# A change to a kernel

A Trainium2 kernel in raw Bass. Each change is traced through the code before it is run; then its result is given, and at the end why.

## The inputs

The reference program's inputs, by name, type and shape:

~~~text
x: float32 [8, 1024, 256]
adj: float32 [8, 1024, 1024]
nodemask: float32 [8, 1024]
L0_gnn_Wqk: float32 [256, 512]
L0_gnn_Wv: float32 [256, 256]
L1_gnn_Wq: float32 [256, 256]
L1_gnn_bq: float32 [256]
L1_gnn_Wk: float32 [256, 256]
L1_gnn_bk: float32 [256]
L1_gnn_Wv: float32 [256, 256]
L1_gnn_bv: float32 [256]
L1_gnn_Wo: float32 [256, 256]
L1_gnn_bo: float32 [256]
L2_gnn_W1: float32 [512, 256]
L2_gnn_b1: float32 [512]
L2_gnn_gamma: float32 [512]
L2_gnn_beta: float32 [512]
L2_gnn_W2: float32 [256, 512]
L2_gnn_b2: float32 [256]
L3_gnn_Wq_w: float32 [256, 256]
L3_gnn_Wq_b: float32 [256]
L3_gnn_Wk_w: float32 [256, 256]
L3_gnn_Wk_b: float32 [256]
L3_gnn_Wv_w: float32 [256, 256]
L3_gnn_Wv_b: float32 [256]
~~~

## The kernel

This version passes the check below. Parts that the changes do not touch are left out, as marked.

~~~python
from contextlib import ExitStack
import concourse.bass as bass
from concourse import mybir
F32 = mybir.dt.float32
F32R = mybir.dt.float32r
ALU = mybir.AluOpType
ACT = mybir.ActivationFunctionType
AX = mybir.AxisListType
P = 128
HALF = 512
EPS = 1e-5
LOWEST = -3.0e38
TINY = 1.2e-38
HEAD_ORDER = (3, 7, 0, 4, 1, 5, 2, 6)
class Signal:
    def __init__(self, sem, per):
        self.sem, self.per = sem, per
    def __call__(self, b, n):
        return self.sem, b * self.per + n
def build_program(nc, x_in, adj_in, adjT_in, mask_in, wqkT0, wv0, w1attn, bq1, bk1, bv1, bo1,
                  w1T, b1, gamma, beta, w2T, b2, w3attn, bq3, bk3, bv3, out):
    B, N, D = x_in.shape
    NT = N // P
    DT = D // P
    NH = N // HALF
    TPH = HALF // P
    HID = w1T.shape[1]
    FT = HID // P
    HEADS = 8
    HD = D // HEADS
    HPG = P // HD
    GROUPS = HEADS // HPG
    UNITS = NT * HEADS
    BOTH = 6
    PTS = 8
    ZS = 3
    ORDER = HEAD_ORDER
    SCORE_SCALE = 2.0 * float(HD) ** -0.5
    W_SCALE = 1.0 / float(D) ** 0.5
    ctx = ExitStack()
    with ctx:
        def sb(name, shape, dt=F32, scope=ctx):
            return scope.enter_context(nc.sbuf_tensor(name, shape, dt))
        def signal(name, per):
            return Signal(ctx.enter_context(nc.semaphore(name)), per)
        adjT = sb("adjT", [P, NT, N])
        x = sb("x", [P, NT, D])
        ident = sb("ident", [P, P])
        ones = sb("ones", [P, P])
# ... lines 50 to 59 left out
        pick = sb("pick", [P, 4, P], F32R)
# ... lines 61 to 78 left out
        be = sb("be", [P, 2, NT])
# ... lines 80 to 82 left out
        def region(*layouts):
            got = []
            for i, layout in enumerate(layouts):
                with ExitStack() as scope:
                    got.append([sb(n if i == 0 else f"{n}_{i}", s, d, scope) for n, s, d in layout])
            sizes = [sum(_bytes(s) for _, s, _ in layout) for layout in layouts]
            sb(f"region_{layouts[0][0][0]}", [P, max(sizes) // 4])
            return got
        def _bytes(shape):
            n = 4
            for s in shape[1:]:
                n *= s
            return n
        (adj0, adj2) = region([("adjN", [P, NT, N], F32)],
                              [("H", [P, NT, N], F32R)])
        (adjN,), (H,) = adj0, adj2
        HW = D + 2
# ... lines 100 to 111 left out
        qS, kS = a1
        _, HT, Uh, Ul, A2T = a2
        _, _, t3T, v3, _, W3, W3v, M3 = a3
        wqk0s, betaB, w3s, bqk, gammaB, bvB, bv1c = asetup
        (p1a, p1b, p2, p2a, p2v, p3, p2c) = region(
            [("khi", [P, GROUPS, N], F32R), ("klo", [P, GROUPS, N], F32R),
             ("qhi", [P, GROUPS, N], F32R), ("qlo", [P, GROUPS, N], F32R), ("hT1", [P, DT, N], F32),
             ("W1", [P, 3, DT, D], F32)],
            [("PT", [P, PTS, NT, P], F32), ("Z", [P, ZS, N], F32), ("rs", [P, HEADS, HD], F32), ("Rs", [P, GROUPS, P], F32)],
            [("h2", [P, NT, HID], F32), ("h2T", [P, FT, N], F32)],
            [("hh", [P, NT, HW], F32R), ("hl", [P, NT, D], F32R), ("wB", [P, N], F32), ("junk", [P, N], F32)],
            [("Vh", [P, NT, D], F32R), ("Vl", [P, NT, D], F32R)],
            [("P3", [P, NH, NT, HALF], F32), ("E3", [P, 2, HALF], F32)],
            [("padc", [P, NH, NT, HALF], F32), ("shiftB", [P, 2, D], F32),
             ("b1B", [P, HID], F32)],
        )
        khi, klo, qhi, qlo, hT1, W1 = p1a
        PT, Z, rs, Rs = p1b
        h2, h2T = p2
        hh, hl, wB, junk = p2a
        Vh, Vl = p2v
        P3, E3 = p3
        _, shiftB, b1B = p2c
# ... lines 135 to 140 left out
        Wq1, Wk1, Wv1 = (W1[:, i] for i in range(3))
        ps = ctx.enter_context(nc.psum_tensor("ps", [P, 8, HALF], F32))
# ... lines 143 to 149 left out
        waited_pool = signal("waited_pool", 0)
        waited_sp = signal("waited_sp", 0)
        adj_in_s = signal("adj_in_s", 16)
        x_in_s = signal("x_in_s", 32)
        out_s = signal("out_s", 16)
        x_free = signal("x_free", 1)
        kS_in = [signal(f"kS_in{j}", 64) for j in range(HPG - 1)]
        qS_in = [[signal(f"qS_in{s}{j}", 64) for j in range(HPG - 1)] for s in range(NH)]
        last_ps = signal("last_ps", 2 * GROUPS * NH)
        lasts = signal("lasts", 2 * GROUPS * NH)
        w2_in = signal("w2_in", 48)
        wB_in = signal("wB_in", 16)
        w3_in = signal("w3_in", 48)
# ... lines 163 to 183 left out
        V_ps = signal("V_ps", NT)
        x0s = signal("x0s", NT)
        xbo = signal("xbo", 1)
        v_ps = signal("v_ps", NT)
        vs = signal("vs", NT)
        kq_ps = signal("kq_ps", 2 * GROUPS * NH)
        hi_s = signal("hi_s", 2 * GROUPS * NH)
        lo_s = signal("lo_s", 2 * GROUPS * NH)
# ... lines 192 to 196 left out
        PT_act = signal("PT_act", UNITS + UNITS // BOTH)
        PT_dve = signal("PT_dve", UNITS - UNITS // BOTH)
        pv_ps = signal("pv_ps", NT * GROUPS)
# ... lines 200 to 253 left out
        NW = 7 + 6 + 4
        def stand(engine, waited):
            engine.sem_inc(waited.sem, 1)
        INVERT, SPREAD, COPY, WEIGH, NORMALISE, PROJECT, ADD = 4, 5, 6, 6, 9, 10, 11
        PARTS = (NT // 2, NT // 2)
        STEPS = UNITS + HEADS + 2
        def group_due(u, lag):
            g, rest = divmod(u - lag, HPG)
            return g if rest == 0 and 0 <= g < NT * GROUPS else None
        def tile_due(u, lag):
            g = group_due(u, lag)
            return g // GROUPS if g is not None and g % GROUPS == GROUPS - 1 else None
        TBANKS = 3
        turns = []
# ... lines 268 to 272 left out
        def turn_bank(use):
            return 4 + turns.index(use) % TBANKS
        def sums_at(t):
            return (7, GROUPS * P) if t < NT - 1 else (0, 0)
        def out_bank(t):
            return turn_bank((t, "out")) if t < NT - 1 else 3
        def evacuates_both(u):
            return u % BOTH == BOTH - 1
        def by_act(u):
            return u + 1 + (u + 1) // BOTH
        def by_dve(u):
            return u + 1 - (u + 1) // BOTH
        KQ = ((0, 0, 0), (0, 0, 1), (0, 1, 0), (1, 0, 0), (1, 0, 1), (0, 1, 1), (1, 1, 0), (1, 1, 1))
        K_DONE, Q0_DONE = 5, 6
        H2T_AT = TPH + 2
        def last_of(n):
            return n // (GROUPS * NH), n // NH % GROUPS, n % NH
        def bank(t):
            return (4 + t) % NT
        def agg_bank(t):
            return t if t < 2 else 6 + t % 2
        def after(l, s):
            return NH * l + s + 1
        def rows(t):
            return slice(t * P, (t + 1) * P)
        def half(n):
            return slice(n * HALF, (n + 1) * HALF)
        def stacked(engine, b, u):
            if u == 0:
                for j in range(HPG - 1):
                    engine.wait_ge(*kS_in[j](b, 64))
            if u == PTS // 2:
                for s in range(NH):
                    for j in range(HPG - 1):
                        engine.wait_ge(*qS_in[s][j](b, 64))
        def heads_of(t):
            return t[:, :].rearrange("p (a n) -> p a n", n=P)
        block = ctx.enter_context(nc.Block())
        @block.sync
        def _(sp):
            def load(dst, src):
                sp.dma_start(dst, src).then_inc(weights_in.sem, 16)
# ... lines 315 to 326 left out
            def load_x(b):
                sp.dma_start(xn[:], x_in[bass.ds(b, 1)].rearrange("o (t p) d -> p (o t) d", p=P)).then_inc(x_in_s.sem, 16)
                sp.dma_start(mask[:], mask_in[bass.ds(b, 1)].rearrange("o p t -> p (o t)")).then_inc(x_in_s.sem, 16)
            def load_adj(b):
                sp.dma_start(adjN[:], adj_in[bass.ds(b, 1)].rearrange("o (t p) n -> p (o t) n", p=P)).then_inc(adj_in_s.sem, 16)
            def load_w1():
                for i in range(3):
                    sp.dma_start(W1[:, i], w1attn[i].rearrange("(t p) d -> p t d", p=P)).then_inc(w1_in.sem, 16)
            def load_adjT(b):
                sp.dma_start(adjT[:], adjT_in[bass.ds(b, 1)].rearrange("o (t p) n -> p (o t) n", p=P)).then_inc(adjT_in_s.sem, 16)
# ... lines 337 to 342 left out
            def batch(b, last):
                def stack(dst, parts, j, cols, done):
                    for r, src in enumerate(parts):
                        to = dst[HD * r:HD * r + HD].rearrange("p (g j) n -> p g j n", j=HPG)[:, :, j, cols]
                        sp.dma_start(to.bitcast(F32), src[HD * j:HD * j + HD, :, cols].bitcast(F32)).then_inc(done.sem, 16)
                sp.wait_ge(*lo_s(b, K_DONE))
                stand(sp, waited_sp)
                for j in range(HPG - 1):
                    stack(kS, (khi, khi, klo, klo), j, slice(0, N), kS_in[j])
                    if j == 0:
                        sp.wait_ge(*lo_s(b, Q0_DONE))
                        stand(sp, waited_sp)
                    stack(qS, (qhi, qlo, qhi, qlo), j, half(0), qS_in[0][j])
                sp.wait_ge(*lo_s(b, 2 * GROUPS * NH))
                stand(sp, waited_sp)
                for j in range(HPG - 1):
                    stack(qS, (qhi, qlo, qhi, qlo), j, half(1), qS_in[1][j])
                sp.wait_ge(*ctxs(b, NT))
                stand(sp, waited_sp)
                if not last:
                    load_w1()
                sp.dma_start(W1h[:], w1T.rearrange("(t p) d -> p t d", p=P)).then_inc(w2_in.sem, 16)
                sp.dma_start(W2g[:], w2T.rearrange("(t p) d -> p t d", p=P)).then_inc(w2_in.sem, 16)
                sp.dma_start(b1B[:], b1.partition_broadcast(P)).then_inc(w2_in.sem, 16)
                sp.dma_start(wB[:], adj_in[bass.ds(b, 1)][0, 0].partition_broadcast(P)).then_inc(wB_in.sem, 16)
                sp.wait_ge(*a3_ps(b, NT))
                stand(sp, waited_sp)
                for i, w in enumerate(w3attn):
                    sp.dma_start(W3v[:, :, 0:D] if i == 2 else W3[:, i], w.rearrange("(t p) d -> p t d", p=P)).then_inc(w3_in.sem, 16)
                if not last:
                    load_x(b + 1)
# ... lines 374 to 395 left out
            def norm_scale(b, l, *halves):
                for s in halves or range(NH):
                    of = slice(TPH * s, TPH * (s + 1))
                    pool.wait_ge(*mvs(b, TPH * after(l, s)))
                    stand(pool, waited_pool)
                    pool.tensor_scalar(ve[:, of], mv[:, of, 1], EPS, 1.0, ALU.add, ALU.mult).then_inc(ves.sem, 1)
                    pool.wait_ge(*ves(b, after(l, s)))
                    pool.tensor_tensor(rstd[:, of], ve[:, of], mhalf[:, of], ALU.pow).then_inc(rstds.sem, 1)
# ... lines 404 to 407 left out
                def negate_max(u):
                    pool.wait_ge(*zs(b, u + 1))
                    pool.tensor_tensor(nm[:, u:u + 1], nm[:, u:u + 1], minus[:], ALU.mult).then_inc(nms.sem, 1)
                def spread_sums(t):
                    pool.wait_ge(*invs(b, t + 1))
                    if t:
                        pool.wait_ge(*R_ps(b, t))
                    stand(pool, waited_pool)
                    pool.tensor_scalar(rs[:], sm[:, HEADS * t:HEADS * t + HEADS].unsqueeze(2).broadcast_to([P, HEADS, HD]),
                                       1.0, None, ALU.mult).then_inc(rss.sem, 1)
                def incidence(t, of):
                    done = pool.tensor_scalar(H[:, t, of], adjN[:, t, of], 0.0, 0.0, ALU.is_equal, ALU.is_equal)
                    if of.stop == N:
                        done.then_inc(Hs.sem, 1)
# ... lines 422 to 453 left out
        def _(dve):
# ... lines 455 to 476 left out
            def statistics(b, l, t, src):
                dve.bn_stats(stats[:, t], src).then_inc(stat.sem, 1)
            def aggregate(b, l, t):
                dve.wait_ge(*stat(b, NT * l + t + 1))
                stand(dve, waited_dve)
                dve.bn_aggr(mv[:, t], stats[:, t]).then_inc(mvs.sem, 1)
            def shift(b, l, s):
                of = slice(TPH * s, TPH * (s + 1))
                dve.wait_ge(*rstds(b, after(l, s)))
                dve.wait_ge(*mvs(b, TPH * after(l, s)))
                dve.scalar_tensor_tensor(nmr[:, of], mv[:, of, 0], -1.0, rstd[:, of], ALU.mult, ALU.mult).then_inc(nmrs.sem, 1)
            def norm0(b, t):
                if t == 0:
                    dve.wait_ge(*x_in_s(b, 32))
                if t < NT:
                    statistics(b, 0, t, xn[:, t])
                if 1 <= t <= NT:
                    aggregate(b, 0, t - 1)
                if t in (TPH + 2, NT + 2):
                    shift(b, 0, (t - 3) // TPH)
            def mask_h(b, t):
                dve.wait_ge(*hs(b, t + 1))
                dve.tensor_scalar(mh[:, t], h[:, t, 0:D], mask[:, t:t + 1], None, ALU.mult).then_inc(mhs.sem, 1)
            def hT_copies(b, n, s):
                for c in range(DT):
                    k = n * 2 * DT + s * DT + c
                    dve.wait_ge(*hT_ps(b, k + 1))
                    dve.tensor_copy((hT, hT1, hT)[n][:, c, half(s)], ps[:, 4 + 2 * s + c]).then_inc(hTs.sem, 1)
            def batch(b, last):
                def lower(lo, hi, t, upper_done, done):
                    dve.wait_ge(*upper_done(b, t + 1))
                    dve.scalar_tensor_tensor(lo[:, t], ps[:, bank(t), 0:D], be[:, 1, t:t + 1], hi[:, t].bitcast(F32),
                                             ALU.mult, ALU.subtract).then_inc(done.sem, 1)
# ... lines 510 to 532 left out
                def residual0(t):
                    dve.wait_ge(*V_ps(b, t // 2 * 2 + 2))
                    dve.scalar_tensor_tensor(x[:, t], ps[:, t // 2, (t % 2) * D:(t % 2 + 1) * D], sw[:, 3, t:t + 1],
                                             xn[:, t], ALU.mult, ALU.add).then_inc(x0s.sem, 1)
                def statistics1(t):
                    dve.wait_ge(*x0s(b, t + 1))
                    statistics(b, 1, t, x[:, t])
# ... lines 540 to 550 left out
                        shift(b, 1, 0)
                hT_copies(b, 1, 0)
                shift(b, 1, 1)
                def copy_v(s):
                    for t in range(TPH * s, TPH * (s + 1)):
                        dve.wait_ge(*v_ps(b, t + 1))
                        dve.tensor_copy(v[:, t], ps[:, 4 + t % 4, 0:D]).then_inc(vs.sem, 1)
                for n in range(2 * GROUPS * NH):
                    s, w, g = KQ[n]
                    bias, hi, lo = ((bk1c, khi, klo), (bq1c, qhi, qlo))[w]
                    if n == GROUPS:
                        hT_copies(b, 1, 1)
                    dve.wait_ge(*hi_s(b, n + 1))
                    dve.scalar_tensor_tensor(lo[:, g, half(s)], ps[:, n % 4], bias[:, g:g + 1],
                                             hi[:, g, half(s)].bitcast(F32), ALU.add, ALU.subtract).then_inc(lo_s.sem, 1)
                copy_v(0)
                copy_v(1)
                dve.wait_ge(*adj_in_s(b, 16))
                def evacuate(u):
                    if evacuates_both(u):
                        return
                    bank = turn_bank((u, 1))
                    stacked(dve, b, u)
                    dve.wait_ge(*T_ps(b, 2 * u + 2))
                    if u >= PTS:
                        dve.wait_ge(*pv_ps(b, (u - PTS) // HPG + 1))
                    dve.tensor_copy(PT[:, u % PTS, NT // 2:NT], heads_of(ps[:, bank])).then_inc(PT_dve.sem, 1)
                def inverse_sums(t):
                    of = slice(HEADS * t, HEADS * t + HEADS)
                    dve.wait_ge(*exps(b, HEADS * (t + 1)))
                    dve.reciprocal(sm[:, of], sm[:, of]).then_inc(invs.sem, 1)
                def normalise(t):
                    dve.wait_ge(*pv_ps(b, GROUPS * (t + 1)))
                    if t == NT - 1:
                        dve.wait_ge(*Rss(b, t + 1))
                    if t:
                        dve.wait_ge(*o_ps(b, t))
                    dve.tensor_tensor(ctxn[:], ps[:, 7, 0:GROUPS * P].rearrange("p (g n) -> p g n", n=P), Rs[:],
                                      ALU.mult).then_inc(ctxs.sem, 1)
                def add_output(t):
                    dve.wait_ge(*o_ps(b, t + 1))
                    if t == 0:
                        dve.wait_ge(*xbo(b, 1))
                    dve.tensor_tensor(x[:, t], ps[:, out_bank(t), 0:D], x[:, t], ALU.add).then_inc(x1s.sem, 1)
                def split_h(s, *tiles):
                    if TPH * s in tiles:
                        shift(b, 2, s)
                        dve.wait_ge(*nmrs(b, after(2, s)))
                    for t in tiles:
                        if t < TPH * (s + 1):
                            dve.tensor_scalar(h[:, t, 0:D], x[:, t], rstd[:, t:t + 1], nmr[:, t:t + 1], ALU.mult, ALU.add).then_inc(h_d.sem, 1)
                        if t > TPH * s:
                            dve.wait_ge(*h_d(b, t))
                            dve.wait_ge(*hhs(b, t))
                            dve.scalar_tensor_tensor(hl[:, t - 1], h[:, t - 1, 0:D], 0.0, hh[:, t - 1, 0:D].bitcast(F32),
                                                     ALU.max, ALU.subtract).then_inc(hls.sem, 1)
                for u in range(STEPS):
# ... lines 608 to 611 left out
                    if u < UNITS:
                        dve.wait_ge(*S_ps(b, u + 1))
                        if u >= ZS:
                            dve.wait_ge(*T_ps(b, 2 * (u - ZS) + 2))
                        stand(dve, waited_dve)
                        dve.tensor_tensor_reduce(Z[:, u % ZS], ps[:, 2 * (u % 2):2 * (u % 2) + 2].rearrange("p a n -> p (a n)"),
                                                 adjN[:, u // HEADS], SCORE_SCALE, LOWEST, ALU.mult, ALU.max,
                                                 nm[:, u:u + 1]).then_inc(zs.sem, 1)
                    if (t := tile_due(u, NORMALISE)) is not None:
                        normalise(t)
                    if (t := tile_due(u, ADD)) is not None:
                        add_output(t)
# ... lines 624 to 631 left out
                        inverse_sums(t)
                split_h(1, *range(TPH, NT + 1))
                for t in range(NT):
                    dve.tensor_scalar(HT[:, t], adjT[:, t], 0.0, None, ALU.not_equal).then_inc(HTs.sem, 1)
                for t in range(NT + 1):
                    if t < NT:
                        dve.wait_ge(*a1_ps(b, t + 1))
                        dve.tensor_scalar(be[:, 0, t:t + 1], ps[:, bank(t), D:D + 1], 1.0, None, ALU.max).then_inc(be_a.sem, 1)
                        dve.wait_ge(*be_a(b, t + 1))
                        dve.reciprocal(be[:, 1, t:t + 1], be[:, 0, t:t + 1]).then_inc(be_b.sem, 1)
# ... lines 642 to 712 left out
                def mask_exp(n):
                    s, kt = n // NT, n % NT
                    dve.wait_ge(*e3s(b, n + 1))
                    dve.tensor_tensor(P3[:, s, kt], E3[:, n % 2], adjT[:, kt, half(s)], ALU.mult).then_inc(p3s.sem, 1)
                def finish(t):
                    dve.wait_ge(*o3_ps(b, t + 1))
                    dve.reciprocal(rden[:, t:t + 1], ps[:, 6 + t % 2, D:D + 1]).then_inc(rd3.sem, 1)
                    dve.wait_ge(*rd3(b, t + 1))
                    dve.scalar_tensor_tensor(x[:, t], ps[:, 6 + t % 2, 0:D], rden[:, t:t + 1], x[:, t], ALU.mult,
                                             ALU.add).then_inc(x3s.sem, 1)
# ... lines 723 to 738 left out
        def _(act):
            def normalise(b, l, src, tiles=range(NT)):
                for t in tiles:
                    if t % TPH == 0:
                        act.wait_ge(*nmrs(b, after(l, t // TPH)))
                    act.activation(h[:, t, 0:D], src[:, t], ACT.Relu, bias=nmr[:, t:t + 1],
                                   scale=rstd[:, t:t + 1]).then_inc(hs.sem, 1)
            def batch(b, last):
                def hT_copies(s):
                    for c in range(DT):
                        act.wait_ge(*hT_ps(b, s * DT + c + 1))
                        act.activation(hT[:, c, half(s)], ps[:, 4 + 2 * s + c], ACT.Copy).then_inc(hTs.sem, 1)
                hT_copies(0)
                hT_copies(1)
                for t in range(NT):
                    act.wait_ge(*g_ps(b, t + 1))
                    if t == 0:
                        act.wait_ge(*chain(b, 1))
                    act.activation(G[:, t], ps[:, 4 + t % 2, 0:D], ACT.Copy, scale=mask16[:, t:t + 1]).then_inc(gs.sem, 1)
                act.wait_ge(*nwms(b, 1))
                act.activation(sw[:, 2], sw[:, 0], ACT.Exp, bias=s1[:, 1:2], accum_out=s1[:, 2:3]).then_inc(es.sem, 1)
                normalise(b, 1, x)
                for n in range(2 * GROUPS * NH):
                    s, w, g = KQ[n]
                    bias, hi = ((bk1c, khi), (bq1c, qhi))[w]
                    act.wait_ge(*kq_ps(b, n + 1))
                    act.activation(hi[:, g, half(s)], ps[:, n % 4], ACT.Identity, bias=bias[:, g:g + 1]).then_inc(hi_s.sem, 1)
                for n in range(2 * GROUPS * NH):
                    w, g, s = last_of(n)
                    act.wait_ge(*last_ps(b, n + 1))
                    act.activation((kS, qS)[w][:, HPG * g + HPG - 1, half(s)], ps[:, n % 4], ACT.Copy).then_inc(lasts.sem, 1)
                def evacuate(u):
                    stacked(act, b, u)
                    for half_of_u in range(1 + evacuates_both(u)):
                        bank = turn_bank((u, half_of_u))
                        act.wait_ge(*T_ps(b, 2 * u + half_of_u + 1))
                        if u >= PTS:
                            act.wait_ge(*pv_ps(b, (u - PTS) // HPG + 1))
                        first = NT // 2 * half_of_u
                        act.activation(PT[:, u % PTS, first:first + NT // 2], heads_of(ps[:, bank]), ACT.Copy).then_inc(PT_act.sem, 1)
                for u in range(STEPS):
                    if (t := tile_due(u, COPY)) is not None:
                        act.wait_ge(*R_ps(b, t + 1))
# ... lines 782 to 787 left out
                                       accum_out=sm[:, u:u + 1]).then_inc(exps.sem, 1)
                    if 1 <= u < UNITS + 1:
                        evacuate(u - 1)
                act.wait_ge(*pv_ps(b, NT * GROUPS - 1))
                act.activation(hh[:, :, D:HW], ones[:, 0:2 * NT].rearrange("p (t c) -> p t c", c=2), ACT.Copy).then_inc(ones_h.sem, 1)
                for t in range(NT):
                    if t % TPH == 0:
# ... lines 795 to 805 left out
                def copy_h2T(s):
                    for f in range(FT):
                        n = FT * s + f
                        act.wait_ge(*h2T_ps(b, n + 1))
                        act.activation(h2T[:, f, half(s)], ps[:, 4 + n % 4], ACT.Copy).then_inc(h2Ts.sem, 1)
# ... lines 811 to 845 left out
        def _(pe):
            def product(dst, pairs):
                for i, (lhsT, rhs) in enumerate(pairs):
                    mm = pe.matmul(dst, lhsT, rhs, start=(i == 0), stop=(i == len(pairs) - 1))
                return mm
# ... lines 851 to 866 left out
            def keep_warm(bank, count):
                for _ in range(count):
                    pe.matmul(ps[:, bank], ident[:], adjT[:, 0, half(0)], start=True, stop=True)
            def transpose_h(b, k, s):
                for c in range(DT):
                    for a in range(TPH):
                        t = TPH * s + a
                        pe.wait_ge(*hs(b, NT * k + t + 1))
                        mm = pe.transpose(ps[:, 4 + 2 * s + c, rows(a)], h[:, t, rows(c)], ident[:])
                    mm.then_inc(hT_ps.sem, 1)
            def batch(b):
                def aggregates(t):
                    if t >= 4:
                        pe.wait_ge(*wrs(b, t - 1))
                    product(ps[:, agg_bank(t), 0:D], [(adjT[:, j, rows(t)], mh[:, j]) for j in range(NT)]).then_inc(agg_ps.sem, 1)
# ... lines 882 to 893 left out
                def values(t):
                    product(ps[:, t // 2, (t % 2) * D:(t % 2 + 1) * D],
                            [(hT[:, c, rows(t)], W0[:, c, D:2 * D]) for c in range(DT)]).then_inc(V_ps.sem, 1)
# ... lines 897 to 903 left out
                for t in range(2, NT):
                    values(t)
                keep_warm(6, 3)
                def project_v(s):
                    for t in range(TPH * s, TPH * (s + 1)):
                        if t >= 4:
                            pe.wait_ge(*vs(b, t - 3))
                        product(ps[:, 4 + t % 4, 0:D], [(hT1[:, c, rows(t)], Wv1[:, c]) for c in range(DT)]).then_inc(v_ps.sem, 1)
                transpose_h(b, 1, 0)
                keep_warm(6, 1)
                pe.wait_ge(*hTs(b, 3 * DT))
                pe.wait_ge(*x0s(b, NT))
                pe.wait_ge(*w1_in(b, 48))
                for n in range(2 * GROUPS * NH):
                    s, w, g = KQ[n]
                    if n == GROUPS:
                        transpose_h(b, 1, 1)
                    if s == 1:
                        pe.wait_ge(*hTs(b, 4 * DT))
                    if n >= 4:
                        pe.wait_ge(*lo_s(b, n - 3))
                    product(ps[:, n % 4], [((Wk1, Wq1)[w][:, c, rows(g)], hT1[:, c, half(s)]) for c in range(DT)]).then_inc(kq_ps.sem, 1)
                project_v(0)
                pe.wait_ge(picks.sem, 16)
                for n in range(2 * GROUPS * NH):
                    w, g, s = last_of(n)
                    pe.wait_ge(*lo_s(b, 2 * GROUPS * NH))
                    if n >= 4:
                        pe.wait_ge(*lasts(b, n - 3))
                    if n == GROUPS * NH:
                        project_v(1)
                    hi, lo = ((khi, klo), (qhi, qlo))[w]
                    product(ps[:, n % 4], [(pick[:, 2 * w], hi[:, g, half(s)]), (pick[:, 2 * w + 1], lo[:, g, half(s)])]).then_inc(last_ps.sem, 1)
                def scores(u):
                    t, hd = u // HEADS, ORDER[u % HEADS]
                    if u >= 2:
                        pe.wait_ge(*zs(b, u - 1))
                    if hd < HPG - 1:
                        if t == 0:
                            pe.wait_ge(*kS_in[hd](b, 64))
                        if t % TPH == 0:
                            pe.wait_ge(*qS_in[t // TPH][hd](b, 64))
                    for s in range(NH):
                        mm = pe.matmul(ps[:, 2 * (u % 2) + s], qS[:, hd, rows(t)], kS[:, hd, half(s)], start=True, stop=True)
                    mm.then_inc(S_ps.sem, 1)
                def wait_bank(use):
                    if turns.index(use) < TBANKS:
                        return
                    n, what = turns[turns.index(use) - TBANKS]
                    if what == "out":
                        pe.wait_ge(*x1s(b, n + 1))
                    elif what == 0 or evacuates_both(n):
                        pe.wait_ge(*PT_act(b, by_act(n) - (what == 0 and evacuates_both(n))))
                    else:
                        pe.wait_ge(*PT_dve(b, by_dve(n)))
                def transposes(u):
                    pe.wait_ge(*exps(b, u + 1))
                    for s in range(2):
                        wait_bank((u, s))
                        for a in range(NT // 2):
                            mm = pe.transpose(ps[:, turn_bank((u, s)), rows(a)], Z[:, u % ZS, rows(NT // 2 * s + a)], ident[:])
                        mm.then_inc(T_ps.sem, 1)
                def spread_inverses(t):
                    pe.wait_ge(*rss(b, t + 1))
                    at, first = sums_at(t)
                    for g in range(GROUPS):
                        mm = pe.matmul(ps[:, at, first + P * g:first + P * (g + 1)],
                                       rs[:, HPG * g:HPG * (g + 1)].rearrange("p h d -> p (h d)"), ident[:], start=True, stop=True)
                    mm.then_inc(R_ps.sem, 1)
                def weighted_values(g, part):
                    if part == 0:
                        pe.wait_ge(*PT_act(b, by_act(HPG * g + HPG - 1)))
                        pe.wait_ge(*PT_dve(b, by_dve(HPG * g + HPG - 1)))
                        t = g // GROUPS
                        if g % GROUPS and t < NT - 1:
                            pe.wait_ge(*Rss(b, t + 1))
                        if g % GROUPS == 0 and t:
                            pe.wait_ge(*ctxs(b, t))
                    for kt in range(sum(PARTS[:part]), sum(PARTS[:part + 1])):
                        for j in range(HPG):
                            hd = ORDER[HPG * (g % GROUPS) + j]
                            mm = pe.matmul(ps[HD * j:HD * j + HD, 7, P * (g % GROUPS):P * (g % GROUPS + 1)],
                                           v[:, kt, HD * hd:HD * hd + HD], PT[:, (HPG * g + j) % PTS, kt],
                                           start=(kt == 0), stop=(kt == NT - 1))
                    if part == len(PARTS) - 1:
                        mm.then_inc(pv_ps.sem, 1)
                def project(t):
                    pe.wait_ge(*ctxs(b, t + 1))
                    if t < NT - 1:
                        wait_bank((t, "out"))
                    product(ps[:, out_bank(t), 0:D], [(ctxn[:, g], Wo1[:, g]) for g in range(GROUPS)]).then_inc(o_ps.sem, 1)
                pe.wait_ge(*vs(b, NT))
                pe.wait_ge(*lasts(b, 2 * GROUPS * NH))
                scores(0)
                scores(1)
                for u in range(STEPS):
                    if (t := tile_due(u, PROJECT)) is not None:
                        project(t)
                    if u == 0:
# ... lines 1003 to 1005 left out
                    for part in range(len(PARTS)):
                        if (g := group_due(u, WEIGH + part)) is not None:
                            weighted_values(g, part)
                    if 0 < u < UNITS:
                        transposes(u)
                    if (t := tile_due(u, SPREAD)) is not None:
                        spread_inverses(t)
                def sum_up(dst, lhs, rhs, ready, bank_free, done, tail=2):
                    def step(n, j):
                        for i in ((0, 1) if j == 0 else (1, 0)):
                            mm = pe.matmul(dst(n, i), lhs(n, j, i), rhs(n, j, i), start=(j == 0 and i == 0),
                                           stop=(j == NT - 1 and i == 0))
                        return mm
# ... lines 1019 to 1033 left out
                def of_edges(hi, lo, width):
                    return (lambda t, i: ps[:, bank(t), 0:(D, width)[i == 0]], lambda t, j, i: H[:, j, rows(t)],
                            lambda t, j, i: (hi, lo)[i][:, j])
                def of_nodes(hi, lo):
                    return (lambda t, i: ps[:, bank(t), 0:D], lambda t, j, i: HT[:, j, rows(t)],
                            lambda t, j, i: (hi, lo)[i][:, j])
# ... lines 1040 to 1113 left out
def kernel(x, adj, nodemask, L0_gnn_Wqk, L0_gnn_Wv, L1_gnn_Wq, L1_gnn_bq, L1_gnn_Wk, L1_gnn_bk, L1_gnn_Wv,
# ... lines 1115 to 1119 left out
    def T(a):
        return np.ascontiguousarray(np.asarray(a).T)
    def columns(a):
        a = np.asarray(a)
        return np.swapaxes(a.reshape(*a.shape[:-1], -1, P), -1, -2)
# ... lines 1125 to 1137 left out
    t = {n: nc.dram_tensor(n, a.shape, mybir.dt.from_np(a.dtype), kind="ExternalInput").ap() for n, a in arrays.items()}
    out = nc.dram_tensor("out", arrays["x_in"].shape, F32, kind="ExternalOutput").ap()
# ... lines 1140 to 1146 left out
~~~

## The check

Each version is built for the chip and then run in the instruction-level simulator with its race detector on. The run must end, and the outputs must be finite and agree with the reference within bounds. A version can fail by a data race, a semaphore race, a deadlock, NaN or inf, wrong values, a read of memory that it has not written, or a refusal by the build. The simulator fills memory that was never written with NaN and refuses most reads of bytes that still belong to an earlier tile. The race detector takes semaphore waits and drains, with what follows from them, as order. Queue order serves between TensorE's matmuls and transposes, except in the row-tile case below; on another engine it does not order a compute instruction's write after an earlier compute instruction's read, whatever the distance. It also counts as data races, when nothing orders them, two engines on one PSUM bank and 32-partition quadrant, reads included; two matmuls from different row tiles of one tiling mode into one bank and quadrant; and two Pool instructions in which different Q7 cores both read or both write the same 16 partitions, the cores being counted from each operand's start partition. A wait on an engine's compute instruction covers its earlier compute instructions. Most reads of SBUF or PSUM bytes last written under another tensor's name are refused, padding included.

## Change 1, to the kernel above

~~~diff
--- before.py
+++ after.py
@@ -33,8 +33,13 @@
     UNITS = NT * HEADS
     BOTH = 6
     PTS = 8
+    PTA = 5
     ZS = 3
     ORDER = HEAD_ORDER
+    KQ = ((0, 0, 0), (0, 0, 1), (0, 1, 0), (1, 0, 0), (1, 0, 1), (0, 1, 1), (1, 1, 0), (1, 1, 1))
+    KQ_BANK = (0, 1, 2, 3, 0, 1, 6, 7)
+    KQ_FIRST = 6
+    LASTS = ((0, 0, 0, 4, 4), (0, 0, 1, 5, 4), (1, 0, 0, 3, 4), (0, 1, 0, 6, 5), (0, 1, 1, 7, 5), (1, 1, 0, 4, 6))
     SCORE_SCALE = 2.0 * float(HD) ** -0.5
     W_SCALE = 1.0 / float(D) ** 0.5
     ctx = ExitStack()
@@ -43,7 +48,6 @@
             return scope.enter_context(nc.sbuf_tensor(name, shape, dt))
         def signal(name, per):
             return Signal(ctx.enter_context(nc.semaphore(name)), per)
-        adjT = sb("adjT", [P, NT, N])
         x = sb("x", [P, NT, D])
         ident = sb("ident", [P, P])
         ones = sb("ones", [P, P])
@@ -93,6 +97,9 @@
             for s in shape[1:]:
                 n *= s
             return n
+        (adjT0, adjT1) = region([("adjT", [P, NT, N], F32)],
+                                [("PTa", [P, PTA, NT, P], F32), ("Z", [P, ZS, N], F32)])
+        (adjT,), (PTa, Z) = adjT0, adjT1
         (adj0, adj2) = region([("adjN", [P, NT, N], F32)],
                               [("H", [P, NT, N], F32R)])
         (adjN,), (H,) = adj0, adj2
@@ -117,7 +124,7 @@
             [("khi", [P, GROUPS, N], F32R), ("klo", [P, GROUPS, N], F32R),
              ("qhi", [P, GROUPS, N], F32R), ("qlo", [P, GROUPS, N], F32R), ("hT1", [P, DT, N], F32),
              ("W1", [P, 3, DT, D], F32)],
-            [("PT", [P, PTS, NT, P], F32), ("Z", [P, ZS, N], F32), ("rs", [P, HEADS, HD], F32), ("Rs", [P, GROUPS, P], F32)],
+            [("stacked", [P, 4, GROUPS, N], F32), ("PTb", [P, PTS - PTA, NT, P], F32), ("rs", [P, HEADS, HD], F32), ("Rs", [P, GROUPS, P], F32)],
             [("h2", [P, NT, HID], F32), ("h2T", [P, FT, N], F32)],
             [("hh", [P, NT, HW], F32R), ("hl", [P, NT, D], F32R), ("wB", [P, N], F32), ("junk", [P, N], F32)],
             [("Vh", [P, NT, D], F32R), ("Vl", [P, NT, D], F32R)],
@@ -126,7 +133,7 @@
              ("b1B", [P, HID], F32)],
         )
         khi, klo, qhi, qlo, hT1, W1 = p1a
-        PT, Z, rs, Rs = p1b
+        _, PTb, rs, Rs = p1b
         h2, h2T = p2
         hh, hl, wB, junk = p2a
         Vh, Vl = p2v
@@ -153,10 +160,11 @@
         x_in_s = signal("x_in_s", 32)
         out_s = signal("out_s", 16)
         x_free = signal("x_free", 1)
-        kS_in = [signal(f"kS_in{j}", 64) for j in range(HPG - 1)]
-        qS_in = [[signal(f"qS_in{s}{j}", 64) for j in range(HPG - 1)] for s in range(NH)]
-        last_ps = signal("last_ps", 2 * GROUPS * NH)
-        lasts = signal("lasts", 2 * GROUPS * NH)
+        kS_in = [[signal(f"kS_in{s}{j}", 64) for j in range(HPG - 1)] for s in range(NH)]
+        qS_in = [[signal(f"qS_in{s}{j}", 64) for j in range(HPG - 1 + s)] for s in range(NH)]
+        last_ps = signal("last_ps", len(LASTS))
+        lasts = signal("lasts", len(LASTS))
+        adjT_back = [signal(f"adjT_back{s}", 16) for s in range(2)]
         w2_in = signal("w2_in", 48)
         wB_in = signal("wB_in", 16)
         w3_in = signal("w3_in", 48)
@@ -184,8 +192,8 @@
         V_ps = signal("V_ps", NT)
         x0s = signal("x0s", NT)
         xbo = signal("xbo", 1)
-        v_ps = signal("v_ps", NT)
-        vs = signal("vs", NT)
+        v_ps = signal("v_ps", NT // 2)
+        vs = signal("vs", NT // 2)
         kq_ps = signal("kq_ps", 2 * GROUPS * NH)
         hi_s = signal("hi_s", 2 * GROUPS * NH)
         lo_s = signal("lo_s", 2 * GROUPS * NH)
@@ -256,6 +264,7 @@
             engine.sem_inc(waited.sem, 1)
         INVERT, SPREAD, COPY, WEIGH, NORMALISE, PROJECT, ADD = 4, 5, 6, 6, 9, 10, 11
         PARTS = (NT // 2, NT // 2)
+        V_AT = 2
         STEPS = UNITS + HEADS + 2
         def group_due(u, lag):
             g, rest = divmod(u - lag, HPG)
@@ -282,11 +291,7 @@
             return u + 1 + (u + 1) // BOTH
         def by_dve(u):
             return u + 1 - (u + 1) // BOTH
-        KQ = ((0, 0, 0), (0, 0, 1), (0, 1, 0), (1, 0, 0), (1, 0, 1), (0, 1, 1), (1, 1, 0), (1, 1, 1))
-        K_DONE, Q0_DONE = 5, 6
         H2T_AT = TPH + 2
-        def last_of(n):
-            return n // (GROUPS * NH), n // NH % GROUPS, n % NH
         def bank(t):
             return (4 + t) % NT
         def agg_bank(t):
@@ -297,14 +302,9 @@
             return slice(t * P, (t + 1) * P)
         def half(n):
             return slice(n * HALF, (n + 1) * HALF)
-        def stacked(engine, b, u):
-            if u == 0:
-                for j in range(HPG - 1):
-                    engine.wait_ge(*kS_in[j](b, 64))
-            if u == PTS // 2:
-                for s in range(NH):
-                    for j in range(HPG - 1):
-                        engine.wait_ge(*qS_in[s][j](b, 64))
+        def PT(u):
+            slot = u % PTS
+            return PTa[:, slot] if slot < PTA else PTb[:, slot - PTA]
         def heads_of(t):
             return t[:, :].rearrange("p (a n) -> p a n", n=P)
         block = ctx.enter_context(nc.Block())
@@ -345,26 +345,41 @@
                     for r, src in enumerate(parts):
                         to = dst[HD * r:HD * r + HD].rearrange("p (g j) n -> p g j n", j=HPG)[:, :, j, cols]
                         sp.dma_start(to.bitcast(F32), src[HD * j:HD * j + HD, :, cols].bitcast(F32)).then_inc(done.sem, 16)
-                sp.wait_ge(*lo_s(b, K_DONE))
+                def stack_k(s, j):
+                    stack(kS, (khi, khi, klo, klo), j, half(s), kS_in[s][j])
+                def stack_q(s, j):
+                    stack(qS, (qhi, qlo, qhi, qlo), j, half(s), qS_in[s][j])
+                sp.wait_ge(*lo_s(b, 2))
                 stand(sp, waited_sp)
                 for j in range(HPG - 1):
-                    stack(kS, (khi, khi, klo, klo), j, slice(0, N), kS_in[j])
-                    if j == 0:
-                        sp.wait_ge(*lo_s(b, Q0_DONE))
-                        stand(sp, waited_sp)
-                    stack(qS, (qhi, qlo, qhi, qlo), j, half(0), qS_in[0][j])
-                sp.wait_ge(*lo_s(b, 2 * GROUPS * NH))
+                    stack_k(0, j)
+                sp.wait_ge(*lo_s(b, 5))
                 stand(sp, waited_sp)
                 for j in range(HPG - 1):
-                    stack(qS, (qhi, qlo, qhi, qlo), j, half(1), qS_in[1][j])
+                    stack_k(1, j)
+                    if j == 0:
+                        sp.wait_ge(*lo_s(b, 6))
+                        stand(sp, waited_sp)
+                    stack_q(0, j)
+                sp.wait_ge(*lo_s(b, 8))
+                stand(sp, waited_sp)
+                for j in range(HPG):
+                    stack_q(1, j)
+                def reload_adjT(part):
+                    tiles = slice(NT // 2 * part, NT // 2 * (part + 1))
+                    sp.dma_start(adjT[:, tiles], adjT_in[bass.ds(b, 1)].rearrange("o (t p) n -> p (o t) n", p=P)[:, tiles]).then_inc(adjT_back[part].sem, 16)
+                sp.wait_ge(*pv_ps(b, NT * GROUPS - 1))
+                stand(sp, waited_sp)
+                reload_adjT(0)
                 sp.wait_ge(*ctxs(b, NT))
                 stand(sp, waited_sp)
-                if not last:
-                    load_w1()
+                reload_adjT(1)
+                sp.dma_start(wB[:], adj_in[bass.ds(b, 1)][0, 0].partition_broadcast(P)).then_inc(wB_in.sem, 16)
                 sp.dma_start(W1h[:], w1T.rearrange("(t p) d -> p t d", p=P)).then_inc(w2_in.sem, 16)
                 sp.dma_start(W2g[:], w2T.rearrange("(t p) d -> p t d", p=P)).then_inc(w2_in.sem, 16)
                 sp.dma_start(b1B[:], b1.partition_broadcast(P)).then_inc(w2_in.sem, 16)
-                sp.dma_start(wB[:], adj_in[bass.ds(b, 1)][0, 0].partition_broadcast(P)).then_inc(wB_in.sem, 16)
+                if not last:
+                    load_w1()
                 sp.wait_ge(*a3_ps(b, NT))
                 stand(sp, waited_sp)
                 for i, w in enumerate(w3attn):
@@ -551,30 +566,25 @@
                         shift(b, 1, 0)
                 hT_copies(b, 1, 0)
                 shift(b, 1, 1)
-                def copy_v(s):
-                    for t in range(TPH * s, TPH * (s + 1)):
-                        dve.wait_ge(*v_ps(b, t + 1))
-                        dve.tensor_copy(v[:, t], ps[:, 4 + t % 4, 0:D]).then_inc(vs.sem, 1)
-                for n in range(2 * GROUPS * NH):
+                def lower_kq(n):
                     s, w, g = KQ[n]
                     bias, hi, lo = ((bk1c, khi, klo), (bq1c, qhi, qlo))[w]
+                    dve.wait_ge(*hi_s(b, n + 1))
+                    dve.scalar_tensor_tensor(lo[:, g, half(s)], ps[:, KQ_BANK[n]], bias[:, g:g + 1],
+                                             hi[:, g, half(s)].bitcast(F32), ALU.add, ALU.subtract).then_inc(lo_s.sem, 1)
+                for n in range(KQ_FIRST):
                     if n == GROUPS:
                         hT_copies(b, 1, 1)
-                    dve.wait_ge(*hi_s(b, n + 1))
-                    dve.scalar_tensor_tensor(lo[:, g, half(s)], ps[:, n % 4], bias[:, g:g + 1],
-                                             hi[:, g, half(s)].bitcast(F32), ALU.add, ALU.subtract).then_inc(lo_s.sem, 1)
-                copy_v(0)
-                copy_v(1)
+                    lower_kq(n)
                 dve.wait_ge(*adj_in_s(b, 16))
                 def evacuate(u):
                     if evacuates_both(u):
                         return
                     bank = turn_bank((u, 1))
-                    stacked(dve, b, u)
                     dve.wait_ge(*T_ps(b, 2 * u + 2))
                     if u >= PTS:
                         dve.wait_ge(*pv_ps(b, (u - PTS) // HPG + 1))
-                    dve.tensor_copy(PT[:, u % PTS, NT // 2:NT], heads_of(ps[:, bank])).then_inc(PT_dve.sem, 1)
+                    dve.tensor_copy(PT(u)[:, NT // 2:NT], heads_of(ps[:, bank])).then_inc(PT_dve.sem, 1)
                 def inverse_sums(t):
                     of = slice(HEADS * t, HEADS * t + HEADS)
                     dve.wait_ge(*exps(b, HEADS * (t + 1)))
@@ -617,6 +627,8 @@
                         dve.tensor_tensor_reduce(Z[:, u % ZS], ps[:, 2 * (u % 2):2 * (u % 2) + 2].rearrange("p a n -> p (a n)"),
                                                  adjN[:, u // HEADS], SCORE_SCALE, LOWEST, ALU.mult, ALU.max,
                                                  nm[:, u:u + 1]).then_inc(zs.sem, 1)
+                    if KQ_FIRST <= (n := KQ_FIRST - 1 + u) < len(KQ):
+                        lower_kq(n)
                     if (t := tile_due(u, NORMALISE)) is not None:
                         normalise(t)
                     if (t := tile_due(u, ADD)) is not None:
@@ -632,6 +644,8 @@
                         inverse_sums(t)
                 split_h(1, *range(TPH, NT + 1))
                 for t in range(NT):
+                    if t % (NT // 2) == 0:
+                        dve.wait_ge(*adjT_back[t // (NT // 2)](b, 16))
                     dve.tensor_scalar(HT[:, t], adjT[:, t], 0.0, None, ALU.not_equal).then_inc(HTs.sem, 1)
                 for t in range(NT + 1):
                     if t < NT:
@@ -758,24 +772,27 @@
                 act.wait_ge(*nwms(b, 1))
                 act.activation(sw[:, 2], sw[:, 0], ACT.Exp, bias=s1[:, 1:2], accum_out=s1[:, 2:3]).then_inc(es.sem, 1)
                 normalise(b, 1, x)
-                for n in range(2 * GROUPS * NH):
+                def upper_kq(n):
                     s, w, g = KQ[n]
                     bias, hi = ((bk1c, khi), (bq1c, qhi))[w]
                     act.wait_ge(*kq_ps(b, n + 1))
-                    act.activation(hi[:, g, half(s)], ps[:, n % 4], ACT.Identity, bias=bias[:, g:g + 1]).then_inc(hi_s.sem, 1)
-                for n in range(2 * GROUPS * NH):
-                    w, g, s = last_of(n)
+                    act.activation(hi[:, g, half(s)], ps[:, KQ_BANK[n]], ACT.Identity, bias=bias[:, g:g + 1]).then_inc(hi_s.sem, 1)
+                for n in range(KQ_FIRST):
+                    upper_kq(n)
+                for n, (w, g, s, at, _) in enumerate(LASTS):
                     act.wait_ge(*last_ps(b, n + 1))
-                    act.activation((kS, qS)[w][:, HPG * g + HPG - 1, half(s)], ps[:, n % 4], ACT.Copy).then_inc(lasts.sem, 1)
+                    act.activation((kS, qS)[w][:, HPG * g + HPG - 1, half(s)], ps[:, at], ACT.Copy).then_inc(lasts.sem, 1)
+                def copy_v(n):
+                    act.wait_ge(*v_ps(b, n + 1))
+                    act.activation(v[:, 2 * n:2 * n + 2].rearrange("p t d -> p (t d)"), ps[:, 7], ACT.Copy).then_inc(vs.sem, 1)
                 def evacuate(u):
-                    stacked(act, b, u)
                     for half_of_u in range(1 + evacuates_both(u)):
                         bank = turn_bank((u, half_of_u))
                         act.wait_ge(*T_ps(b, 2 * u + half_of_u + 1))
                         if u >= PTS:
                             act.wait_ge(*pv_ps(b, (u - PTS) // HPG + 1))
                         first = NT // 2 * half_of_u
-                        act.activation(PT[:, u % PTS, first:first + NT // 2], heads_of(ps[:, bank]), ACT.Copy).then_inc(PT_act.sem, 1)
+                        act.activation(PT(u)[:, first:first + NT // 2], heads_of(ps[:, bank]), ACT.Copy).then_inc(PT_act.sem, 1)
                 for u in range(STEPS):
                     if (t := tile_due(u, COPY)) is not None:
                         act.wait_ge(*R_ps(b, t + 1))
@@ -788,7 +805,10 @@
                                        accum_out=sm[:, u:u + 1]).then_inc(exps.sem, 1)
                     if 1 <= u < UNITS + 1:
                         evacuate(u - 1)
-                act.wait_ge(*pv_ps(b, NT * GROUPS - 1))
+                    if KQ_FIRST + u < len(KQ):
+                        upper_kq(KQ_FIRST + u)
+                    if 0 <= u - V_AT < NT // 2:
+                        copy_v(u - V_AT)
                 act.activation(hh[:, :, D:HW], ones[:, 0:2 * NT].rearrange("p (t c) -> p t c", c=2), ACT.Copy).then_inc(ones_h.sem, 1)
                 for t in range(NT):
                     if t % TPH == 0:
@@ -904,50 +924,53 @@
                 for t in range(2, NT):
                     values(t)
                 keep_warm(6, 3)
-                def project_v(s):
-                    for t in range(TPH * s, TPH * (s + 1)):
-                        if t >= 4:
-                            pe.wait_ge(*vs(b, t - 3))
-                        product(ps[:, 4 + t % 4, 0:D], [(hT1[:, c, rows(t)], Wv1[:, c]) for c in range(DT)]).then_inc(v_ps.sem, 1)
+                def project_kq(n):
+                    s, w, g = KQ[n]
+                    product(ps[:, KQ_BANK[n]], [((Wk1, Wq1)[w][:, c, rows(g)], hT1[:, c, half(s)]) for c in range(DT)]).then_inc(kq_ps.sem, 1)
+                def project_v(n):
+                    if n:
+                        pe.wait_ge(*vs(b, n))
+                    else:
+                        pe.wait_ge(*lo_s(b, len(KQ)))
+                    for i in range(2):
+                        mm = product(ps[:, 7, i * D:(i + 1) * D], [(hT1[:, c, rows(2 * n + i)], Wv1[:, c]) for c in range(DT)])
+                    mm.then_inc(v_ps.sem, 1)
                 transpose_h(b, 1, 0)
                 keep_warm(6, 1)
                 pe.wait_ge(*hTs(b, 3 * DT))
                 pe.wait_ge(*x0s(b, NT))
                 pe.wait_ge(*w1_in(b, 48))
-                for n in range(2 * GROUPS * NH):
-                    s, w, g = KQ[n]
+                for n in range(KQ_FIRST):
                     if n == GROUPS:
                         transpose_h(b, 1, 1)
-                    if s == 1:
+                    if KQ[n][0] == 1:
                         pe.wait_ge(*hTs(b, 4 * DT))
                     if n >= 4:
                         pe.wait_ge(*lo_s(b, n - 3))
-                    product(ps[:, n % 4], [((Wk1, Wq1)[w][:, c, rows(g)], hT1[:, c, half(s)]) for c in range(DT)]).then_inc(kq_ps.sem, 1)
-                project_v(0)
+                    project_kq(n)
                 pe.wait_ge(picks.sem, 16)
-                for n in range(2 * GROUPS * NH):
-                    w, g, s = last_of(n)
-                    pe.wait_ge(*lo_s(b, 2 * GROUPS * NH))
-                    if n >= 4:
-                        pe.wait_ge(*lasts(b, n - 3))
-                    if n == GROUPS * NH:
-                        project_v(1)
+                for n, (w, g, s, at, split) in enumerate(LASTS):
+                    pe.wait_ge(*lo_s(b, split))
+                    if n == len(LASTS) - 1:
+                        pe.wait_ge(*lasts(b, 1))
                     hi, lo = ((khi, klo), (qhi, qlo))[w]
-                    product(ps[:, n % 4], [(pick[:, 2 * w], hi[:, g, half(s)]), (pick[:, 2 * w + 1], lo[:, g, half(s)])]).then_inc(last_ps.sem, 1)
+                    product(ps[:, at], [(pick[:, 2 * w], hi[:, g, half(s)]), (pick[:, 2 * w + 1], lo[:, g, half(s)])]).then_inc(last_ps.sem, 1)
                 def scores(u):
                     t, hd = u // HEADS, ORDER[u % HEADS]
                     if u >= 2:
                         pe.wait_ge(*zs(b, u - 1))
-                    if hd < HPG - 1:
-                        if t == 0:
-                            pe.wait_ge(*kS_in[hd](b, 64))
-                        if t % TPH == 0:
-                            pe.wait_ge(*qS_in[t // TPH][hd](b, 64))
+                    j = hd % HPG
+                    if hd < HPG - 1 and t == 0:
+                        for s in range(NH):
+                            pe.wait_ge(*kS_in[s][j](b, 64))
+                    if hd < len(qS_in[t // TPH]) and t % TPH == 0:
+                        pe.wait_ge(*qS_in[t // TPH][j](b, 64))
                     for s in range(NH):
                         mm = pe.matmul(ps[:, 2 * (u % 2) + s], qS[:, hd, rows(t)], kS[:, hd, half(s)], start=True, stop=True)
                     mm.then_inc(S_ps.sem, 1)
                 def wait_bank(use):
                     if turns.index(use) < TBANKS:
+                        pe.wait_ge(*(lasts(b, len(LASTS)) if turns.index(use) < 2 else lo_s(b, KQ_FIRST + 1)))
                         return
                     n, what = turns[turns.index(use) - TBANKS]
                     if what == "out":
@@ -975,6 +998,8 @@
                         pe.wait_ge(*PT_act(b, by_act(HPG * g + HPG - 1)))
                         pe.wait_ge(*PT_dve(b, by_dve(HPG * g + HPG - 1)))
                         t = g // GROUPS
+                        if g == 0:
+                            pe.wait_ge(*vs(b, NT // 2))
                         if g % GROUPS and t < NT - 1:
                             pe.wait_ge(*Rss(b, t + 1))
                         if g % GROUPS == 0 and t:
@@ -983,7 +1008,7 @@
                         for j in range(HPG):
                             hd = ORDER[HPG * (g % GROUPS) + j]
                             mm = pe.matmul(ps[HD * j:HD * j + HD, 7, P * (g % GROUPS):P * (g % GROUPS + 1)],
-                                           v[:, kt, HD * hd:HD * hd + HD], PT[:, (HPG * g + j) % PTS, kt],
+                                           v[:, kt, HD * hd:HD * hd + HD], PT(HPG * g + j)[:, kt],
                                            start=(kt == 0), stop=(kt == NT - 1))
                     if part == len(PARTS) - 1:
                         mm.then_inc(pv_ps.sem, 1)
@@ -992,10 +1017,13 @@
                     if t < NT - 1:
                         wait_bank((t, "out"))
                     product(ps[:, out_bank(t), 0:D], [(ctxn[:, g], Wo1[:, g]) for g in range(GROUPS)]).then_inc(o_ps.sem, 1)
-                pe.wait_ge(*vs(b, NT))
-                pe.wait_ge(*lasts(b, 2 * GROUPS * NH))
+                pe.wait_ge(*lasts(b, 3))
                 scores(0)
+                pe.wait_ge(*lasts(b, 4))
+                project_kq(KQ_FIRST)
+                pe.wait_ge(*lasts(b, len(LASTS)))
                 scores(1)
+                project_kq(KQ_FIRST + 1)
                 for u in range(STEPS):
                     if (t := tile_due(u, PROJECT)) is not None:
                         project(t)
@@ -1006,6 +1034,8 @@
                     for part in range(len(PARTS)):
                         if (g := group_due(u, WEIGH + part)) is not None:
                             weighted_values(g, part)
+                    if 0 <= u - V_AT < NT // 2:
+                        project_v(u - V_AT)
                     if 0 < u < UNITS:
                         transposes(u)
                     if (t := tile_due(u, SPREAD)) is not None:
~~~

### Trace

**Step 1, inventory.** The printed uses fit D=256, N=1024: NT=8, NH=2, HPG=4, GROUPS=2, HD=32, 64 units.
- Constants: PTA=5, KQ, KQ_BANK, KQ_FIRST=6, LASTS, V_AT=2.
- Space: adjT becomes a region shared with PTa and Z. PTb follows a 32 KiB filler "stacked".
- Semaphores: kS_in per half, qS_in[1] gains j=3, last_ps/lasts 6, v_ps/vs 4, adjT_back[2].
- SP: earlier stacking, adjT reload in two parts, load_w1 moved later.
- DVE: copy_v leaves, lower_kq(6), (7) enter the unit loop, HT waits for adjT_back, stacked waits go.
- ACT: six LASTS copies, upper_kq(6), (7) and copy_v in the loop, pv_ps wait before ones_h removed.
- PE: new banks, project_kq(6), (7) around scores(1), project_v in the loop, new first-turn waits.

**Step 2, bytes.** adjT is 32768 B. PTa is 5*4096=20480 and Z 3*4096=12288, total 32768. Second region: khi..qlo 32768, hT1 to 40960, W1 to 47104. New layout: filler 32768, PTb 12288 to 45056, rs to 46080, Rs to 47104. The old layout also reached 47104, so the total does not grow. `_bytes` is defined before the new region call.

**Step 3, split operands.** Does each stacking read finished halves? KQ gives k half 0 at n=0,1 (lo_s 2); k half 1 at n=3,4 (lo_s 5); q half 0 at n=2,5 (lo_s 6); q half 1 at n=6,7 (lo_s 8). SP waits 2, 5, 6, 8. LASTS needs n=0, 3, 2 with split 4, then n=1, 4 with split 5, and n=5 with split 6. All agree. qS j=3 half 1 is now brought by `for j in range(HPG): stack_q(1, j)`.

**Step 4, consumers.** ORDER starts 3, 7, 0, 4. For t=0, heads 3 and 7 come from LASTS: `lasts(b, 3)` before scores(0) covers kS head 3 in both halves and qS half 0; `lasts(b, len(LASTS))` covers head 7. Heads 0, 1, 2 wait for both kS_in halves and precede 4, 5, 6. At t=4, hd=3 < len(qS_in[1])=4, so `qS_in[1][3]` is waited before head 3, and head 7 follows. Each signal receives four DMAs of 16, hence 64.

**Step 5, banks before the loop.** kq 4 and 5 reuse banks 0 and 1 after lo_s 1 and 2. LASTS banks are 4, 5, 3, 6, 7, 4. Banks 4, 5 were freed by hTs 6, banks 6, 7 by hTs 8 (waited at n=3), bank 3 by lo_s 4; the second use of bank 4 waits lasts(1). scores(0) writes banks 0, 1: their last readers are lower 4, 5, and LASTS n=5 waited lo_s 6. project_kq(6) into bank 6 waits lasts(4), the copy of that bank. scores(1) uses banks 2, 3 after lo_s 3 and lasts(3). project_kq(7) into bank 7 follows lasts(6).

**Step 6, banks in the loop.** Turns use 4, 5, 6. Indices 0, 1 wait lasts(6); index 2 waits lo_s(7), whose lower_kq(6) itself waited hi_s(7), so both readers of bank 6 are done. Bank 7: project_v(0) waits lo_s(8), project_v(n) waits vs(n), and group 0 at u=6 waits vs(4). Could ACT and DVE meet in bank 6 or 7 during kq 6, 7? DVE waits hi_s first.

**Step 7, deadlock.** ACT u=0 runs upper_kq(6), needing kq_ps 7, issued before the loop. DVE u=1 runs lower_kq(6) after Z(1). ACT u=1: exp(1), evacuate(0), upper_kq(7). DVE u=2: Z(2), lower_kq(7). PE u=2: project_v(0) needs lo_s 8, which needs only scores(2) and transposes(0); transposes(1) needs lo_s 7 from DVE u=1. The lines at `if u == 0:` and DVE's 608 to 611 are left out; any evacuation of a unit up to 1 there needs only transposes(1), ahead of project_v(0). Middle: project_v(3) at PE u=5 waits vs(3), from ACT u=4, which needs T_ps of unit 3. Group 0 at u=6 needs copy_v(3) at ACT u=5, fed by PE u=5. No cycle.

**Step 8, PTb and rs over hT1 and Wv1.** project_v still reads hT1 in the loop. Is PTb slot 5 (unit 5) written too soon? project_v(3) at PE u=5 stands before transposes(5), and the evacuation waits its T_ps 11 or 12. DVE's first PTb write is unit 6, later still. rs lies exactly on Wv1 (45056). Pool waits invs 1, which waits exps 8; scores(7) alone might precede project_v(3). That leaves a suspicion. However, exp(7) follows copy_v(3) on ACT, which waited v_ps 4. The Trainium skill's PSUM page calls the ScalarE queue strict FIFO, and a wait on an engine's compute instruction covers its earlier compute instructions, so this is ordered.

**Step 9, PTa and Z over adjT.** Printed earlier readers, aggregates and keep_warm, are on PE, ahead of S_ps 1 and T_ps 1. Reload part 0 covers bytes 0 to 16383, PTa slots 0 to 3. After pv_ps 15, group 14 (units 56 to 59) is done and units 60 to 63 use slots 4 to 7. Part 1 covers slot 4 and Z and waits ctxs 8, after pv_ps 16, behind transposes(63). HT waits adjT_back[0] at t=0 and [1] at t=4; one DMA of 16 each per batch, so no early fill. The name is adjT again in every byte. The left-out PE lines may call keep_warm, which reads adjT; nothing printed shows such a call in the gap.

**Step 10, removed waits.** `stacked` guarded PT over khi..qlo; these no longer share bytes. hh and hl now lie on khi, klo, qhi. The pv_ps wait before ones_h guarded PT. Do stacking DMAs still read there? Every kS_in and qS_in was waited by scores, and S_ps, zs, nms carry that to ACT's exps, S_ps directly to DVE. wB and b1B load after ctxs 8. load_w1 overlays PTb, rs and Rs, whose last readers are PE and normalise, also before ctxs 8.

**Step 11, operands.** copy_v writes v[:, 2n:2n+2] as 512 contiguous fp32 from ps[:, 7], both 256-column products; legal for ScalarE. The two products share one bank one after another; the second start clears bits, not data, and the first is finished. `PT(u)[:, ...]` indexes an access pattern, as `Wv1[:, c]` does.

**Step 12, weighing.** No printed place fails. The riskiest access is rs and PTb over hT1/W1 while project_v runs late; it is closed by `act.wait_ge(*v_ps(b, n + 1))` and by project_v standing ahead of transposes(5). What remains is an unseen adjT reader between attention and reload. The forecast is a pass.

Verdict before the run: it passes the check (chance of passing: 77 in 100).

### Result

The version passed the check. It also gave the right result on a Trainium2 chip.

## Why change 1 passed

A near version failed with a semaphore race:

~~~text
SemaphoreRace: DVE (I-2229) waits for semaphore $128 adjT_back >= 16, which can be met by SP (I-163) (incremented it to 16) and also by SP (I-170) (incremented it to 32): on hardware the wait may pass after either.
~~~

From that version to this one:

~~~diff
--- before.py
+++ after.py
@@ -165,5 +165,5 @@
         last_ps = signal("last_ps", len(LASTS))
         lasts = signal("lasts", len(LASTS))
-        adjT_back = signal("adjT_back", 32)
+        adjT_back = [signal(f"adjT_back{s}", 16) for s in range(2)]
         w2_in = signal("w2_in", 48)
         wB_in = signal("wB_in", 16)
@@ -366,12 +366,13 @@
                 for j in range(HPG):
                     stack_q(1, j)
-                def reload_adjT(tiles):
-                    sp.dma_start(adjT[:, tiles], adjT_in[bass.ds(b, 1)].rearrange("o (t p) n -> p (o t) n", p=P)[:, tiles]).then_inc(adjT_back.sem, 16)
+                def reload_adjT(part):
+                    tiles = slice(NT // 2 * part, NT // 2 * (part + 1))
+                    sp.dma_start(adjT[:, tiles], adjT_in[bass.ds(b, 1)].rearrange("o (t p) n -> p (o t) n", p=P)[:, tiles]).then_inc(adjT_back[part].sem, 16)
                 sp.wait_ge(*pv_ps(b, NT * GROUPS - 1))
                 stand(sp, waited_sp)
-                reload_adjT(slice(0, NT // 2))
+                reload_adjT(0)
                 sp.wait_ge(*ctxs(b, NT))
                 stand(sp, waited_sp)
-                reload_adjT(slice(NT // 2, NT))
+                reload_adjT(1)
                 sp.dma_start(wB[:], adj_in[bass.ds(b, 1)][0, 0].partition_broadcast(P)).then_inc(wB_in.sem, 16)
                 sp.dma_start(W1h[:], w1T.rearrange("(t p) d -> p t d", p=P)).then_inc(w2_in.sem, 16)
@@ -645,5 +646,5 @@
                 for t in range(NT):
                     if t % (NT // 2) == 0:
-                        dve.wait_ge(*adjT_back(b, 16 * (t // (NT // 2) + 1)))
+                        dve.wait_ge(*adjT_back[t // (NT // 2)](b, 16))
                     dve.tensor_scalar(HT[:, t], adjT[:, t], 0.0, None, ALU.not_equal).then_inc(HTs.sem, 1)
                 for t in range(NT + 1):
~~~

The change moves PTa and Z onto adjT, so `adjT` is fetched again in two DMAs, and `HT[:, t]` may read each half only once that half has landed.

- Part 0 is issued after pv_ps 15. Only units 60 to 63 then remain, in slots 4 to 7, so the first 16384 bytes are free.
- Part 1 is issued after ctxs 8.
- `adjT_back = [signal(f"adjT_back{s}", 16) for s in range(2)]` gives each DMA its own semaphore, and DVE waits with `adjT_back[t // (NT // 2)](b, 16)`.

The near version raised one `signal("adjT_back", 32)` from both DMAs and waited for 16 at t=0. The message names that wait on DVE (I-2229), which SP I-163 (to 16) or I-170 (to 32) can meet. Only the two reloads raise `adjT_back`, so these are the first and the second reload. Nothing waits for the first reload before the second is issued.

The rule is in the message and the Trainium skill's DMA page: two DMAs in flight on one semaphore can fill each other's count, so an intermediate value does not show which bytes landed. By that page a chip could build HT from stale adjT bytes (not run). With separate semaphores, 16 means all of one part.

The trace in hindsight. The forecast was right. Step 9 checked, with "one DMA of 16 each per batch, so no early fill", the very point on which the near version failed.

Step 8 has one false detail: "rs lies exactly on Wv1 (45056)". rs starts there but fills 1024 of Wv1's 2048 bytes, and Rs fills the other 1024. The ordering through copy_v(3) and exps 8 still protects both.

Steps 6, 7 and 10 rest partly on left-out lines: the list of turns, the `if u == 0:` body with DVE's evacuation calls, and ACT's wait before the exponential. The pass settles, for the simulator's check, the doubts over those lines and over an unseen adjT reader in the gap.

To carry over. When a reload is split into several DMAs that can be in flight together and a consumer waits for each part, check that each part has its own semaphore and that the wait asks for that DMA's full 16. Check also that each part is issued only after the last reader of the bytes it overwrites.
